# A change to a kernel

A Trainium2 kernel in raw Bass for eight cores. Each change is traced through the code before it is run; then its result is given, and at the end why.

## The inputs

From the reference program:

~~~python
kernel_name = 'mk_prb_d1_jaxref_2048_5848e3'
def setup_inputs(seed: int = 0):
    np.random.seed(seed)
    _w = jnp.asarray
    def _L0_attn_setup():
        import jax, jax.numpy as jnp
        import numpy as np
        HIDDEN = 2048
        NUM_HEADS = 16
        HEAD_DIM = HIDDEN // NUM_HEADS
        SCALE = HEAD_DIM ** (-0.5)
        key = jax.random.key(seed)
        ks = jax.random.split(key, 5)
        B, S = (2, 2048)
        init = HIDDEN ** (-0.5)
        return {'hidden_states': jax.random.normal(ks[0], (B, S, HIDDEN), dtype=jnp.float32), 'Wq': jax.random.normal(ks[1], (HIDDEN, HIDDEN), dtype=jnp.float32) * init, 'Wk': jax.random.normal(ks[2], (HIDDEN, HIDDEN), dtype=jnp.float32) * init, 'Wv': jax.random.normal(ks[3], (HIDDEN, HIDDEN), dtype=jnp.float32) * init, 'Wo': jax.random.normal(ks[4], (HIDDEN, HIDDEN), dtype=jnp.float32) * init}
    _L0_attn_in = _L0_attn_setup()
    def _L0_ffn_setup():
        import jax, jax.numpy as jnp
        import numpy as np
        B_, S, D = (4, 4096, 2048)
        OUT = 2048
        E, R = (8, 16)
        ALPHA = 32.0
        SCALING = ALPHA / R
        key = jax.random.key(seed)
        ks = jax.random.split(key, 6)
        x = jax.random.normal(ks[0], (B_, S, D), dtype=jnp.float32)
        W_base = jax.random.normal(ks[1], (OUT, D), dtype=jnp.float32) * D ** (-0.5)
        b_base = jax.random.normal(ks[2], (OUT,), dtype=jnp.float32) * 0.01
        router_W = jax.random.normal(ks[3], (E, D), dtype=jnp.float32) * D ** (-0.5)
        A = jax.random.normal(ks[4], (E, R, D), dtype=jnp.float32) * D ** (-0.5)
        Bw = jax.random.normal(ks[5], (E, OUT, R), dtype=jnp.float32) * 0.02
        return {'x': x, 'W_base': W_base, 'b_base': b_base, 'router_W': router_W, 'A': A, 'Bw': Bw}
    _L0_ffn_in = _L0_ffn_setup()
    _d = {
        "L0_attn_hidden_states": _L0_attn_in["hidden_states"],
        "L0_attn_Wq": _L0_attn_in["Wq"],
        "L0_attn_Wk": _L0_attn_in["Wk"],
        "L0_attn_Wv": _L0_attn_in["Wv"],
        "L0_attn_Wo": _L0_attn_in["Wo"],
        "L0_ffn_W_base": _L0_ffn_in["W_base"],
        "L0_ffn_b_base": _L0_ffn_in["b_base"],
        "L0_ffn_router_W": _L0_ffn_in["router_W"],
        "L0_ffn_A": _L0_ffn_in["A"],
        "L0_ffn_Bw": _L0_ffn_in["Bw"],
    }
    _x0 = _d["L0_attn_hidden_states"]
    _d["L0_attn_hidden_states"] = jax.random.normal(jax.random.fold_in(jax.random.key(seed), 1), (4, 2048, 2048), dtype=_x0.dtype)
    del _x0
    return _d
~~~

## The kernel

This version passes the check below. Parts that the changes do not touch are left out, as marked.

~~~python
import numpy as np
import ml_dtypes
import concourse.bass as bass
import concourse.mybir as mybir
from contextlib import ExitStack
from concourse.bass_utils import run_bass_kernel_spmd
F32 = mybir.dt.float32
BF16 = mybir.dt.bfloat16
AF = mybir.ActivationFunctionType
ALU = mybir.AluOpType
AX = mybir.AxisListType
D = 2048
S = 2048
SO = 1024
H = 16
E = 8
R = 16
NC_ = 16
TW = 256
NX = S // TW
XT = NC_ * TW
NT = S // 128
ER = E * R
AW = ER + E
WC = NC_ * 128
SCALE = 128.0 ** -0.5
SHIFT = -24.0
EPS = 1e-5
LAG = 3
NP = 5
BY_ROW = (5, 6, 7)
PRO = (("V", 0), ("V", 1), ("V", 2), ("V", 3), ("K", 0), ("Q", 0), ("V", 4), ("V", 5), ("V", 6), ("V", 7), ("K", 1),
       ("Q", 1), ("V", 8), ("V", 9), ("V", 10), ("V", 11), ("K", 2), ("V", 12), ("V", 13), ("V", 14), ("K", 3),
       ("V", 15))
def pro_evicted(m):
    n = sum(kind == "V" for kind, _ in PRO[:m + 1])
    return n, m + 1 - n
def slot_units(h):
    if h < 15:
        units = [("K", s, 16) for s in range(4)] + [("Q", s, 16) for s in range(2)]
        if h < 12:
            units += [("V", 4 * (h % 4) + i, 16) for i in range(4)]
        return units
    return [("A", t, 4) for t in range(8)] + [("B", 0, 16), ("T", 0, 2), ("B", 1, 16)]
def ticks_after(h, t):
    total = sum(u[2] for u in slot_units(h))
    steps = 15 if 12 <= h < 15 else 16
    return min(total, -(-total * (t + 1) // steps))
def units_ending(h, t):
    out, at = [], 0
    before = ticks_after(h, t - 1) if t > 0 else 0
    for i, u in enumerate(slot_units(h)):
        at += u[2]
        if before < at <= ticks_after(h, t):
            out.append(i)
    return out
UNITS_BEFORE = [sum(10 if k < 12 else 6 for k in range(h)) for h in range(16)]
def turn(h, t):
    return 16 * h + t + max(h - 1, 0) + (1 if h >= 1 and t >= 2 else 0)
def sum_turn(h):
    return 16 * (h + 1) + 2 + h if h < 15 else turn(15, 15) + 1
def build():
    nc = bass.Bass("TRN2", target_bir_lowering=False)
    x_d = nc.dram_tensor("x", [NX, 128, NC_, TW], F32, kind="ExternalInput").ap()
    wq_d = nc.dram_tensor("wq", [H, 128, WC], F32, kind="ExternalInput").ap()
    wk_d = nc.dram_tensor("wk", [H, 128, WC], F32, kind="ExternalInput").ap()
    wv_d = nc.dram_tensor("wv", [4, 4, 128, WC], F32, kind="ExternalInput").ap()
    wo_d = nc.dram_tensor("wo", [NC_, 128, WC], F32, kind="ExternalInput").ap()
    wb_d = nc.dram_tensor("wb", [NC_, 128, WC], F32, kind="ExternalInput").ap()
    aw_d = nc.dram_tensor("aw", [128, NC_ * AW], F32, kind="ExternalInput").ap()
    bw_d = nc.dram_tensor("bw", [ER, D], F32, kind="ExternalInput").ap()
    bb_d = nc.dram_tensor("bb", [128, NC_], F32, kind="ExternalInput").ap()
    eye_d = nc.dram_tensor("eye", [128, 128], BF16, kind="ExternalInput").ap()
    xt_d = nc.dram_tensor("xt", [len(BY_ROW), 128, 2, D], F32, kind="ExternalInput").ap()
    y_d = nc.dram_tensor("y", [D, SO], F32, kind="ExternalOutput").ap()
    with ExitStack() as top:
        EC = top.enter_context
        def sb(name, shape, dt):
            return EC(nc.sbuf_tensor(name, shape, dt))
        xn_s = sb("xn_s", [128, NX * XT], BF16)
        attn_s = sb("attn_s", [128, H * SO], BF16)
# ... lines 82 to 93 left out
        mean_s = sb("mean_s", [128, 128], BF16)
# ... lines 95 to 108 left out
        sq_s = attn_s[:, 0:2 * XT]
# ... lines 110 to 113 left out
        mb_s = scr[:, 6 * TW:8 * TW]
        rb_s = scr[:, 8 * TW:16 * TW]
        xt_s = (attn_s[:, 12 * 1024:16 * 1024], attn_s[:, XT:2 * XT])
        stg_s = v_s[:, 0:NT * 512].bitcast(F32)
        P0 = EC(nc.psum_tensor("P0", [128, 1024], F32))
        P1 = EC(nc.psum_tensor("P1", [128, 1024], F32))
        PAV = EC(nc.psum_tensor("PAV", [128, 1024], F32))
        PPJ = EC(nc.psum_tensor("PPJ", [128, 1024], F32))
        PS = (P0, P1)
        def bank(b):
            return (P0, P1, PAV, PPJ)[b // 2][:, (b % 2) * 512:(b % 2 + 1) * 512]
        def sem(name):
            return EC(nc.semaphore(name))
        d_x = [sem(f"d_x{i}") for i in range(2 * NX)]
        d_xt = [sem(f"d_xt{i}") for i in range(len(BY_ROW))]
        d_x2 = [sem(f"d_x2{i}") for i in range(4)]
        d_w0 = [sem(f"d_w0{i}") for i in range(2)]
        d_wv = [sem(f"d_wv{i}") for i in range(4)]
        d_wk = [sem(f"d_wk{i}") for i in range(2)]
        d_wq = [sem(f"d_wq{i}") for i in range(2)]
        d_wo = [sem(f"d_wo{i}") for i in range(8)]
        d_xr = [sem(f"d_xr{i}") for i in range(4)]
        d_y = [sem(f"d_y{i}") for i in range(4)]
        d_aw, d_bw, d_bb, d_eye = (sem(n) for n in ("d_aw", "d_bw", "d_bb", "d_eye"))
        s_bn, s_mv, s_dm, s_dr, s_c2, a_lt, a_rt, a_ac, a_mv = (
            sem(n) for n in ("s_bn", "s_mv", "s_dm", "s_dr", "s_c2", "a_lt", "a_rt", "a_ac", "a_mv"))
        s_const, s_mp, s_mean, s_cen, s_sp, s_r, s_kq, s_xn, s_ev, s_rt, s_coll, s_norm, s_y = (
            sem(n) for n in ("s_const", "s_mp", "s_mean", "s_cen", "s_sp", "s_r", "s_kq", "s_xn", "s_ev", "s_rt",
                             "s_coll", "s_norm", "s_y"))
        a_warm, a_sq, a_ln, a_rstd, a_ev, a_turn, a_rec = (
            sem(n) for n in ("a_warm", "a_sq", "a_ln", "a_rstd", "a_ev", "a_turn", "a_rec"))
        t_m1, t_m2, t_s1, t_s2, t_r, t_pro, t_unit, t_sc, t_av, t_sum, t_base, t_y = (
            sem(n) for n in ("t_m1", "t_m2", "t_s1", "t_s2", "t_r", "t_pro", "t_unit", "t_sc", "t_av", "t_sum",
                             "t_base", "t_y"))
        xn4 = xn_s[:].rearrange("p (t c k) -> p t c k", c=NC_, k=TW)
        def xslice(c, s):
            return xn4[:, 2 * s:2 * s + 2, c, :]
        def xtok(c, t):
            o = (t // 2) * XT + c * TW + (t % 2) * 128
            return xn_s[:, o:o + 128]
        def two(ap):
            return ap.rearrange("p (a b) -> p a b", b=TW)
        def wslot(i):
            return w_s[:, i * WC:(i + 1) * WC]
        def wk(h, c):
            return wslot(4 + 2 * (h % 2))[:, c * 128:(c + 1) * 128]
        def wq(h, c):
            return wslot(5 + 2 * (h % 2))[:, c * 128:(c + 1) * 128]
        def wv(c):
            return w_s[:, c * 512:(c + 1) * 512]
        def kbuf(h):
            return k_s[:, (h % 2) * S:(h % 2 + 1) * S]
        def qbuf(h):
            return q_s[:, (h % 2) * SO:(h % 2 + 1) * SO]
        def vbuf(g, t):
            o = ((g % 2) * NT + t) * 512
            return v_s[:, o:o + 512]
        def pbuf(i):
            return p_s[:, (i % NP) * SO:(i % NP + 1) * SO]
        def sumbuf(h):
            return sum_s[:, (h % 2) * SO:(h % 2 + 1) * SO]
        def ybank(u):
            return bank(((6, 7), (0, 1), (2, 3), (4, 5))[u // 2 % 4][u % 2])
        def xres(u):
            return stg_s[:, (u % 4) * 512:(u % 4 + 1) * 512]
        def yout(u):
            return stg_s[:, (4 + u % 4) * 512:(5 + u % 4) * 512]
        block = EC(nc.Block())
        @block.sync
        def _(e):
            e.dma_start(out=eye_s[:], in_=eye_d).then_inc(d_eye, 16)
            e.dma_start(out=bb_s[:], in_=bb_d).then_inc(d_bb, 16)
            for u in range(32):
                j, s = u // 2, u % 2
                if u == 0:
                    e.wait_ge(t_av, 16 * 12)
                if u >= 4:
                    e.wait_ge(s_y, u - 3)
                e.dma_start(out=two(xres(u)), in_=x_d[2 * s:2 * s + 2, :, j, :].rearrange("t p k -> p t k")
                            ).then_inc(d_xr[u % 4], 16)
        @block.gpsimd
        def _(e):
            def load_x(i):
                for half in range(2):
                    o = i * XT + half * (XT // 2)
                    e.dma_start(out=xn_s[:, o:o + XT // 2].rearrange("p (c k) -> p c k", k=TW),
                                in_=x_d[i, :, half * 8:half * 8 + 8, :]).then_inc(d_x[2 * i + half], 16)
            def load_wv(g):
                for part in range(4):
                    e.dma_start(out=wslot(part), in_=wv_d[g, part]).then_inc(d_wv[part], 16)
            def load_wkq(h):
                e.dma_start(out=wslot(4 + 2 * (h % 2)), in_=wk_d[h]).then_inc(d_wk[h % 2], 16)
                e.dma_start(out=wslot(5 + 2 * (h % 2)), in_=wq_d[h]).then_inc(d_wq[h % 2], 16)
            def load_wo(n):
                src = (wb_d, wo_d)[n % 2][n // 2]
                e.dma_start(out=wslot(n % 8), in_=src).then_inc(d_wo[n % 8], 16)
            load_x(0)
            load_x(1)
# ... lines 212 to 214 left out
            for part in range(1, 4):
                e.dma_start(out=wslot(part), in_=wv_d[0, part]).then_inc(d_wv[part], 16)
            load_wkq(0)
            for k in range(4):
                o = 2 * XT + k * (XT // 4)
                e.dma_start(out=xn_s[:, o:o + XT // 4].rearrange("p (c k) -> p c k", k=TW),
                            in_=x_d[2, :, 4 * k:4 * k + 4, :]).then_inc(d_x2[k], 16)
            load_x(3)
            load_x(4)
            for k, i in enumerate(BY_ROW):
# ... lines 225 to 257 left out
        def _(e):
# ... lines 259 to 263 left out
            e.memset(c_s[:, 2:3], 0.0).then_inc(s_const, 1)
            def xchunks(i, half):
                o = i * XT + half * (XT // 2)
                return xn_s[:, o:o + XT // 2].rearrange("p (c k) -> p c k", k=TW)
            def rows(buf, i):
                return buf[:, i * TW:(i + 1) * TW].unsqueeze(1).to_broadcast([128, NC_ // 2, TW])
            def mean_parts(i):
                e.wait_ge(t_m1, i - 2)
                if i >= 4:
                    e.wait_ge(t_m2, i)
                e.tensor_copy(mp_s[:, 0:TW], bank(0)[:, 0:TW]).then_inc(s_mp, 1)
                e.wait_ge(s_mp, 2 * i - 5)
                e.tensor_sub(mp_s[:, TW:2 * TW], bank(0)[:, 0:TW], mp_s[:, 0:TW]).then_inc(s_mp, 1)
            def centre(i):
                e.wait_ge(t_m2, i + 1)
                if i >= 2:
                    e.wait_ge(s_cen, 2 * i - 2)
                e.tensor_copy(mb_s[:, (i % 2) * TW:(i % 2 + 1) * TW], bank(1)[:, 0:TW]).then_inc(s_mean, 1)
                e.wait_ge(s_mean, i + 1)
                if i == 2:
                    for k in range(4):
                        part = xn_s[:, 2 * XT + k * (XT // 4):2 * XT + (k + 1) * (XT // 4)].rearrange(
                            "p (c k) -> p c k", k=TW)
                        e.tensor_sub(part, part, mb_s[:, 0:TW].unsqueeze(1).to_broadcast([128, 4, TW])
                                     ).then_inc(s_cen if k % 2 else s_c2, 1)
                    return
                for half in range(2):
                    if i in BY_ROW:
                        e.wait_ge(d_x[2 * i + half], 16)
                    e.tensor_sub(xchunks(i, half), xchunks(i, half), rows(mb_s, i % 2)).then_inc(s_cen, 1)
            def square_parts(i):
                e.wait_ge(t_s1, i + 1)
                if i >= 1:
                    e.wait_ge(t_s2, i)
                e.tensor_copy(sp_s[:, 0:TW], bank(2)[:, 0:TW]).then_inc(s_sp, 1)
                e.wait_ge(s_sp, 2 * i + 1)
                e.tensor_sub(sp_s[:, TW:2 * TW], bank(2)[:, 0:TW], sp_s[:, 0:TW]).then_inc(s_sp, 1)
            def by_token(i):
                e.wait_ge(t_r, i + 1)
                e.tensor_copy(r_s[:, 2 * i:2 * i + 2], bank(3)[:, TW:TW + 2]).then_inc(s_r, 1)
            def row_moments(i, k):
                n = BY_ROW.index(i)
                if k == 0:
                    e.wait_ge(d_xt[n], 16)
                if n >= 1:
                    e.wait_ge(s_mv, 2 * n)
                for j in range(4):
                    e.bn_stats(out=bn_s[:, (4 * k + j) * 6:(4 * k + j + 1) * 6],
                               in_=xt_s[n % 2][:, k * D + j * 512:k * D + (j + 1) * 512]).then_inc(s_bn, 1)
                e.wait_ge(s_bn, 8 * n + 4 * k + 4)
                o = 2 * (2 * n + k)
                e.bn_aggr(out=mv_s[:, o:o + 2], in_=bn_s[:, 24 * k:24 * k + 24]).then_inc(s_mv, 1)
# ... lines 316 to 331 left out
            def evict_kq(kind, s):
                m = PRO.index((kind, s))
                e.wait_ge(t_pro, m + 1)
                e.wait_ge(a_rstd, 2 * s + 2)
                dst = kbuf(0) if kind == "K" else qbuf(0)
                e.tensor_mul(dst[:, s * 512:(s + 1) * 512], bank(4 + m % 4), rb_s[:, s * 512:(s + 1) * 512]
                             ).then_inc(s_kq, 1)
            def scale(i):
                e.wait_ge(t_pro, (6, 6, 12, 12, 17, 17, 22, 22)[i])
                e.wait_ge(a_rstd, i + 1)
                if i not in BY_ROW:
                    e.wait_ge(a_sq, 2 * i + 2)
                e.wait_ge(s_cen, 2 * i + 2)
                for half in range(2):
                    e.tensor_mul(xchunks(i, half), xchunks(i, half), rows(rb_s, i)).then_inc(s_xn, 1)
            centre(0)
            centre(1)
            square_parts(0)
            square_parts(1)
            by_token(0)
            by_token(1)
            evict_kq("K", 0)
            evict_kq("Q", 0)
            centre(2)
            mean_parts(3)
            centre(3)
            square_parts(2)
            mean_parts(4)
            by_token(2)
            square_parts(3)
            centre(4)
# ... lines 363 to 385 left out
            def collapse(g):
                h, t = g // 16, g % 16
                e.wait_ge(a_turn, turn(h, t) + 1)
                if t == 0:
                    if h >= 2:
                        e.wait_ge(t_sum, h - 1)
                    e.tensor_copy(sumbuf(h), pbuf(g)).then_inc(s_coll, 1)
                else:
                    e.wait_ge(s_coll, g)
                    e.tensor_add(sumbuf(h), sumbuf(h), pbuf(g)).then_inc(s_coll, 1)
            def normalise(h):
                e.wait_ge(a_rec, h + 1)
                e.wait_ge(t_av, 16 * (h + 1))
                e.tensor_mul(attn_s[:, h * SO:(h + 1) * SO], PAV[:], rec_s[:]).then_inc(s_norm, 1)
# ... lines 400 to 441 left out
            for u in range(31):
                j = u // 2
                e.wait_ge(t_y, u + 1)
                e.wait_ge(d_xr[u % 4], 16 * (u // 4 + 1))
                if u >= 4:
                    e.wait_ge(d_y[u % 4], 16 * (u // 4))
                e.scalar_tensor_tensor(yout(u), ybank(u), bb_s[:, j:j + 1], xres(u),
                                       ALU.add, ALU.add).then_inc(s_y, 1)
            for half in range(2):
                part = slice(half * TW, (half + 1) * TW)
                e.wait_ge(t_y, 32 + half)
                if half == 0:
                    e.wait_ge(d_xr[3], 16 * 8)
                    e.wait_ge(d_y[3], 16 * 7)
                e.scalar_tensor_tensor(yout(31)[:, part], ybank(31 + half)[:, 0:TW], bb_s[:, 15:16],
                                       xres(31)[:, part], ALU.add, ALU.add).then_inc(s_y, 1)
        @block.scalar
        def _(e):
            e.wait_ge(s_const, 1)
            e.activation(warm_s[:], c_s[:, 2:3], AF.Exp, bias=c_s[:, 2:3]).then_inc(a_warm, 1)
            def square(i):
                for half in range(2):
                    e.wait_ge(s_cen, 2 * i + half + 1)
                    if i >= 2:
                        e.wait_ge(t_s1, i - 1)
                    o, q = i * XT + half * (XT // 2), (i % 2) * XT + half * (XT // 2)
                    e.activation(sq_s[:, q:q + XT // 2], xn_s[:, o:o + XT // 2], AF.Square,
                                 bias=c_s[:, 2:3]).then_inc(a_sq, 1)
            def rstd(i):
                e.wait_ge(t_s2, i + 1)
                if i >= 1:
                    e.wait_ge(a_rstd, i)
                e.activation(ln_s, bank(3)[:, 0:TW], AF.Ln, bias=c_s[:, 1:2]).then_inc(a_ln, 1)
                e.wait_ge(a_ln, i + 1)
                e.activation(rb_s[:, i * TW:(i + 1) * TW], ln_s, AF.Exp, bias=c_s[:, 2:3],
                             scale=-0.5).then_inc(a_rstd, 1)
            def last_row_moments():
                rows, o = xt_s[0][:, D:2 * D], 2 * (2 * 2 + 1)
                e.wait_ge(d_xt[2], 16)
                e.activation(rows, rows, AF.Copy, accum_out=ac_s[:, 0:1]).then_inc(a_ac, 1)
                e.wait_ge(a_ac, 1)
                e.activation(mv_s[:, o:o + 1], ac_s[:, 0:1], AF.Copy, scale=1.0 / D).then_inc(a_ac, 1)
                e.activation(ac_s[:, 1:2], ac_s[:, 0:1], AF.Copy, scale=-1.0 / D).then_inc(a_ac, 1)
                e.wait_ge(a_ac, 3)
                e.activation(rows, rows, AF.Square, bias=ac_s[:, 1:2], accum_out=ac_s[:, 2:3]).then_inc(a_ac, 1)
                e.wait_ge(a_ac, 4)
                e.activation(mv_s[:, o + 1:o + 2], ac_s[:, 2:3], AF.Copy, scale=1.0 / D).then_inc(a_mv, 1)
            def row_rstd(i):
                n = BY_ROW.index(i)
                e.wait_ge(s_mv, 2 * n + 1 if i == 7 else 2 * n + 2)
                if i == 7:
                    e.wait_ge(a_mv, 1)
                if n >= 1:
                    e.wait_ge(a_rt, n)
                e.activation(lt_s[:], mv_s[:, 4 * n:4 * n + 4].rearrange("p (k v) -> p k v", v=2)[:, :, 1], AF.Ln,
                             bias=c_s[:, 1:2]).then_inc(a_lt, 1)
                e.wait_ge(a_lt, n + 1)
                e.activation(r_s[:, 2 * i:2 * i + 2], lt_s[:], AF.Exp, bias=c_s[:, 2:3], scale=-0.5).then_inc(a_rt, 1)
            def spread_rstd(i):
                e.wait_ge(t_s2, i + 1)
                e.activation(rb_s[:, i * TW:(i + 1) * TW], bank(2)[:, 0:TW], AF.Copy).then_inc(a_rstd, 1)
            def evict_v(*tiles):
                for t in tiles:
                    m = PRO.index(("V", t))
                    e.wait_ge(t_pro, m + 1)
                    if t // 2 not in BY_ROW:
                        e.wait_ge(s_r, t // 2 + 1)
                    else:
                        e.wait_ge(a_rt, BY_ROW.index(t // 2) + 1)
                    e.activation(vbuf(0, t), bank(4 + m % 4), AF.Copy, scale=r_s[:, t:t + 1]).then_inc(a_ev, 1)
# ... lines 512 to 535 left out
            def recip(h):
                e.wait_ge(t_sum, h + 1)
                if h >= 1:
                    e.wait_ge(s_norm, h)
                e.activation(rec_s[:], PS[sum_turn(h) % 2][:], AF.Ln, bias=c_s[:, 2:3]).then_inc(a_turn, 1)
                e.wait_ge(a_turn, sum_turn(h) + 1)
                e.activation(rec_s[:], rec_s[:], AF.Exp, bias=c_s[:, 2:3], scale=-1.0).then_inc(a_rec, 1)
# ... lines 543 to 567 left out
        def _(e):
            e.wait_ge(s_const, 1)
            def quarter(out, c):
                return out[32 * (c % 4):32 * (c % 4) + 32, 0:TW]
            def spin(n):
                for _ in range(n):
                    e.matmul(bank(7)[:, 0:128], lhsT=ones_s[:], rhs=ones_s[:], start=True, stop=True)
            def mean_whole(i):
                if i >= 1:
                    e.wait_ge(s_mean, i)
                for c in range(NC_):
                    if i == 1 and c == 8:
                        spin(20)
                    if i == 2 and c % 4 == 0:
                        e.wait_ge(d_x2[c // 4], 16)
                    if i < 2 and c % 8 == 0:
                        e.wait_ge(d_x[2 * i + c // 8], 16)
                    last = e.matmul(bank(1)[:, 0:TW], lhsT=mean_s[:], rhs=xn4[:, i, c, :],
                                    start=(c == 0), stop=(c == NC_ - 1))
                last.then_inc(t_m2, 1)
            def mean_parts(i):
                if i >= 4:
                    e.wait_ge(s_mp, 2)
                for c in range(NC_):
                    if c % 8 == 0:
                        e.wait_ge(d_x[2 * i + c // 8], 16)
                    last = e.matmul(quarter(bank(0), c), lhsT=mean_s[:, 0:32], rhs=xn4[:, i, c, :],
                                    start=(c < 4), stop=(c >= NC_ - 4), tile_position=(0, 32 * (c % 4)))
                last.then_inc(t_m1, 1)
            def mean(i):
                e.wait_ge(s_mean, i)
                for k in range(2):
                    e.wait_ge(s_mp, 2 * (i - 3) + k + 1)
                    last = e.matmul(bank(1)[:, 0:TW], lhsT=comb_s[:], rhs=mp_s[:, k * TW:(k + 1) * TW],
                                    start=(k == 0), stop=(k == 1))
                last.then_inc(t_m2, 1)
            def square_parts(i):
                if i >= 1:
                    e.wait_ge(s_sp, 2 * i)
                for c in range(NC_):
                    if c % 8 == 0:
                        e.wait_ge(a_sq, 2 * i + c // 8 + 1)
                    o = (i % 2) * XT + c * TW
                    last = e.matmul(quarter(bank(2), c), lhsT=mean_s[:, 0:32], rhs=sq_s[:, o:o + TW],
                                    start=(c < 4), stop=(c >= NC_ - 4), tile_position=(0, 32 * (c % 4)))
                last.then_inc(t_s1, 1)
            def variance(i):
                if i >= 1:
                    e.wait_ge(a_ln, i)
                    e.wait_ge(s_r, i)
                for k in range(2):
                    e.wait_ge(s_sp, 2 * i + k + 1)
                    last = e.matmul(bank(3)[:, 0:TW], lhsT=comb_s[:], rhs=sp_s[:, k * TW:(k + 1) * TW],
                                    start=(k == 0), stop=(k == 1))
                last.then_inc(t_s2, 1)
            def by_token(i):
                e.wait_ge(a_rstd, i + 1)
                for k in range(2):
                    o = i * TW + k * 128
                    last = e.matmul(bank(3)[:, TW + k:TW + k + 1], lhsT=rb_s[0:1, o:o + 128], rhs=ones_s[0:1, 0:1],
                                    start=True, stop=True)
                last.then_inc(t_r, 1)
            def spread(i):
                n = BY_ROW.index(i)
                e.wait_ge(s_mean, i)
                e.wait_ge(s_dm, 2 * n + 2)
                e.matmul(bank(1)[:, 0:TW], lhsT=ones_s[:], rhs=dm_s[:], start=True, stop=True).then_inc(t_m2, 1)
                if n == 0:
                    e.wait_ge(s_sp, 10)
                else:
                    e.wait_ge(a_rstd, i)
                e.wait_ge(s_dr, 2 * n + 2)
                e.matmul(bank(2)[:, 0:TW], lhsT=ones_s[:], rhs=dr_s[:], start=True, stop=True).then_inc(t_s2, 1)
            def pro_bank(m):
                if m >= 4:
                    v, kq = pro_evicted(m - 4)
                    if PRO[m - 4][0] == "V":
                        e.wait_ge(a_ev, v)
                    else:
                        e.wait_ge(s_kq, kq)
                return bank(4 + m % 4)
            def pro_v(t):
                out = pro_bank(PRO.index(("V", t)))
                for c in range(NC_):
                    if t in (4, 5) and c % 8 == 0:
                        e.wait_ge(s_c2, c // 8 + 1)
                    if t in (4, 5) and c % 8 == 4:
                        e.wait_ge(s_cen, 5 + c // 8)
                    if t not in (4, 5) and c % 8 == 0:
                        e.wait_ge(s_cen, 2 * (t // 2) + c // 8 + 1)
                    last = e.matmul(out, lhsT=xtok(c, t), rhs=wv(c), start=(c == 0), stop=(c == NC_ - 1))
                    if c == NC_ - 1:
                        last.then_inc(t_pro, 1)
                    if c == 7:
                        yield
            def pro_kq(kind, s):
                out = pro_bank(PRO.index((kind, s)))
                e.wait_ge(s_cen, 4 * s + 4)
                w = wk if kind == "K" else wq
                for c in range(NC_):
                    last = e.matmul(two(out), lhsT=w(0, c), rhs=xslice(c, s), start=(c == 0), stop=(c == NC_ - 1))
                    if c == NC_ - 1:
                        last.then_inc(t_pro, 1)
                    if c == 7:
                        yield
            def both(unit):
                for _ in unit:
                    pass
# ... lines 676 to 705 left out
            both(pro_kq("K", 0))
            by_token(1)
            e.wait_ge(d_wq[0], 16)
            both(pro_kq("Q", 0))
            mean_whole(2)
            both(pro_v(4))
            mean_parts(3)
            unit = pro_v(5)
            next(unit)
            mean(3)
            both(unit)
            square_parts(2)
            unit = pro_v(6)
            next(unit)
            variance(2)
            both(unit)
            mean_parts(4)
            unit = pro_v(7)
            next(unit)
# ... lines 725 to 758 left out
            def base(j, s, out):
                n = 2 * j
                e.wait_ge(d_wo[n % 8], 16 * (n // 8 + 1))
                for c in range(NC_):
                    last = e.matmul(two(out), lhsT=wslot(n % 8)[:, c * 128:(c + 1) * 128], rhs=xslice(c, s),
                                    start=(c == 0), stop=False)
                    if c == NC_ - 1 and s == 1:
                        last.then_inc(t_base, 1)
                    yield
            def fill(h):
                for i, (kind, idx, _) in enumerate(slot_units(h)):
                    n = UNITS_BEFORE[h] + (8 if kind == "T" else i)
                    if kind == "B":
                        e.wait_ge(s_ev, UNITS_BEFORE[15] + 7 + 2 * idx)
                        yield from base(0, idx, ybank(idx))
                        continue
# ... lines 775 to 779 left out
                    if kind == "K":
                        if idx == 0:
                            e.wait_ge(d_wk[(h + 1) % 2], 16 * ((h + 1) // 2 + 1))
                        if h == 0:
                            e.wait_ge(s_xn, 4 * idx + 4)
                        for c in range(NC_):
                            last = e.matmul(two(out), lhsT=wk(h + 1, c), rhs=xslice(c, idx),
                                            start=(c == 0), stop=(c == NC_ - 1))
                            if c == NC_ - 1:
                                last.then_inc(t_unit, 1)
                            yield
                    if kind == "Q":
                        if idx == 0:
                            e.wait_ge(d_wq[(h + 1) % 2], 16 * ((h + 1) // 2 + 1))
                        for c in range(NC_):
                            last = e.matmul(two(out), lhsT=wq(h + 1, c), rhs=xslice(c, idx),
                                            start=(c == 0), stop=(c == NC_ - 1))
                            if c == NC_ - 1:
                                last.then_inc(t_unit, 1)
                            yield
                    if kind == "V":
                        if idx == 0:
                            for part in range(4):
                                e.wait_ge(d_wv[part], 16 * (h // 4 + (1 if part == 0 else 2)))
                        for c in range(NC_):
                            last = e.matmul(out, lhsT=xtok(c, idx), rhs=wv(c), start=(c == 0), stop=(c == NC_ - 1))
# ... lines 806 to 828 left out
            def scores(h, t):
                if t == 0:
                    if h == 0:
                        e.wait_ge(s_kq, 6)
                        e.wait_ge(s_mean, NX)
                    else:
                        e.wait_ge(s_ev, UNITS_BEFORE[h - 1] + 6)
                if turn(h, t) == 1:
# ... lines 837 to 859 left out
            def row_sums(h):
                e.wait_ge(s_coll, 16 * (h + 1))
                e.wait_ge(a_turn, sum_turn(h) - 1)
                for s in range(2):
                    last = e.matmul(PS[sum_turn(h) % 2][:, s * 512:(s + 1) * 512], lhsT=ones_s[:],
                                    rhs=sumbuf(h)[:, s * 512:(s + 1) * 512], start=True, stop=True)
                last.then_inc(t_sum, 1)
# ... lines 867 to 911 left out
            for half in range(2):
                e.wait_ge(s_y, 24 + half)
                out = ybank(31 + half)[:, 0:TW]
                o = SO - 2 * TW + half * TW
                for c in range(NC_):
                    e.matmul(out, lhsT=wslot(30 % 8)[:, c * 128:(c + 1) * 128], rhs=xn4[:, 2 + half, c, :],
                             start=(c == 0), stop=False)
                e.matmul(out, lhsT=bw_s[:, 15 * 128:16 * 128], rhs=ht_s[:, o:o + TW], start=False, stop=False)
                for h in range(H):
                    last = e.matmul(out, lhsT=wslot(31 % 8)[:, h * 128:(h + 1) * 128],
# ... lines 922 to 924 left out
def _heads(w):
    w = np.asarray(w, np.float32).reshape(NC_, 128, NC_, 128)
    return np.ascontiguousarray(w.transpose(0, 3, 2, 1)).reshape(NC_, 128, WC)
def kernel(L0_attn_hidden_states, L0_attn_Wq, L0_attn_Wk, L0_attn_Wv,
# ... lines 929 to 931 left out
    B = x.shape[0]
# ... lines 933 to 947 left out
    for core in range(2 * B):
        b, g = divmod(core, 2)
        seq = np.roll(x[b], -g * SO, axis=0)
        m = dict(shared)
        m["xt"] = np.ascontiguousarray(np.stack([seq[i * TW:(i + 1) * TW].reshape(2, 128, D).transpose(1, 0, 2)
                                                 for i in BY_ROW]))
        m["x"] = np.ascontiguousarray(seq.reshape(NX, TW, NC_, 128).transpose(0, 3, 2, 1))
        in_maps.append(m)
    nc = build()
    res = run_bass_kernel_spmd(nc, in_maps, core_ids=list(range(2 * B)))
    out = np.empty((B, S, D), dtype=np.float32)
    for core in range(2 * B):
# ... lines 960 to 963 left out
~~~

## The check

Each version is built for the chip and then run in the instruction-level simulator with its race detector on. The run must end, and the outputs must be finite and agree with the reference within bounds. A version can fail by a data race, a semaphore race, a deadlock, NaN or inf, wrong values, a read of memory that it has not written, or a refusal by the build. The simulator fills memory that was never written with NaN and refuses most reads of bytes that still belong to an earlier tile.

## Change 1, to the kernel above

~~~diff
--- before.py
+++ after.py
@@ -28,6 +28,7 @@
 EPS = 1e-5
 LAG = 3
 NP = 5
+SPLIT = (2, 3)
 BY_ROW = (5, 6, 7)
 PRO = (("V", 0), ("V", 1), ("V", 2), ("V", 3), ("K", 0), ("Q", 0), ("V", 4), ("V", 5), ("V", 6), ("V", 7), ("K", 1),
        ("Q", 1), ("V", 8), ("V", 9), ("V", 10), ("V", 11), ("K", 2), ("V", 12), ("V", 13), ("V", 14), ("K", 3),
@@ -55,13 +56,15 @@
             out.append(i)
     return out
 UNITS_BEFORE = [sum(10 if k < 12 else 6 for k in range(h)) for h in range(16)]
+def means_before(i):
+    return i + sum(k < i for k in SPLIT)
 def turn(h, t):
     return 16 * h + t + max(h - 1, 0) + (1 if h >= 1 and t >= 2 else 0)
 def sum_turn(h):
     return 16 * (h + 1) + 2 + h if h < 15 else turn(15, 15) + 1
 def build():
     nc = bass.Bass("TRN2", target_bir_lowering=False)
-    x_d = nc.dram_tensor("x", [NX, 128, NC_, TW], F32, kind="ExternalInput").ap()
+    x_d = nc.dram_tensor("x", [NX, 128, XT], F32, kind="ExternalInput").ap()
     wq_d = nc.dram_tensor("wq", [H, 128, WC], F32, kind="ExternalInput").ap()
     wk_d = nc.dram_tensor("wk", [H, 128, WC], F32, kind="ExternalInput").ap()
     wv_d = nc.dram_tensor("wv", [4, 4, 128, WC], F32, kind="ExternalInput").ap()
@@ -126,7 +129,6 @@
             return EC(nc.semaphore(name))
         d_x = [sem(f"d_x{i}") for i in range(2 * NX)]
         d_xt = [sem(f"d_xt{i}") for i in range(len(BY_ROW))]
-        d_x2 = [sem(f"d_x2{i}") for i in range(4)]
         d_w0 = [sem(f"d_w0{i}") for i in range(2)]
         d_wv = [sem(f"d_wv{i}") for i in range(4)]
         d_wk = [sem(f"d_wk{i}") for i in range(2)]
@@ -147,12 +149,19 @@
                              "t_base", "t_y"))
         xn4 = xn_s[:].rearrange("p (t c k) -> p t c k", c=NC_, k=TW)
         def xslice(c, s):
+            if s == 1:
+                return xn_s[:, 2 * XT:4 * XT].rearrange("p (t c k) -> p t c k", c=NC_, k=128)[:, :, c, :]
             return xn4[:, 2 * s:2 * s + 2, c, :]
+        def pair(buf, o, c):
+            return buf[:, o:o + XT].rearrange("p (t c k) -> p t c k", c=NC_, k=128)[:, :, c, :]
         def xtok(c, t):
+            if t // 2 in SPLIT:
+                o = t * (XT // 2) + c * 128
+                return xn_s[:, o:o + 128]
             o = (t // 2) * XT + c * TW + (t % 2) * 128
             return xn_s[:, o:o + 128]
-        def two(ap):
-            return ap.rearrange("p (a b) -> p a b", b=TW)
+        def two(ap, s=0):
+            return ap.rearrange("p (a b) -> p a b", b=128 if s == 1 else TW)
         def wslot(i):
             return w_s[:, i * WC:(i + 1) * WC]
         def wk(h, c):
@@ -189,15 +198,21 @@
                     e.wait_ge(t_av, 16 * 12)
                 if u >= 4:
                     e.wait_ge(s_y, u - 3)
-                e.dma_start(out=two(xres(u)), in_=x_d[2 * s:2 * s + 2, :, j, :].rearrange("t p k -> p t k")
-                            ).then_inc(d_xr[u % 4], 16)
+                if s == 0:
+                    src = x_d[0:2, :, j * TW:(j + 1) * TW].rearrange("t p k -> p t k")
+                    e.dma_start(out=two(xres(u)), in_=src).then_inc(d_xr[u % 4], 16)
+                else:
+                    for i in SPLIT:
+                        src = x_d[i].rearrange("p (h w) -> p h w", h=2)[:, :, j * 128:(j + 1) * 128]
+                        dst = xres(u)[:, (i - 2) * TW:(i - 1) * TW].rearrange("p (h k) -> p h k", h=2)
+                        e.dma_start(out=dst, in_=src).then_inc(d_xr[u % 4], 16)
         @block.gpsimd
         def _(e):
             def load_x(i):
                 for half in range(2):
                     o = i * XT + half * (XT // 2)
-                    e.dma_start(out=xn_s[:, o:o + XT // 2].rearrange("p (c k) -> p c k", k=TW),
-                                in_=x_d[i, :, half * 8:half * 8 + 8, :]).then_inc(d_x[2 * i + half], 16)
+                    e.dma_start(out=xn_s[:, o:o + XT // 2], in_=x_d[i, :, half * (XT // 2):(half + 1) * (XT // 2)]
+                                ).then_inc(d_x[2 * i + half], 16)
             def load_wv(g):
                 for part in range(4):
                     e.dma_start(out=wslot(part), in_=wv_d[g, part]).then_inc(d_wv[part], 16)
@@ -215,10 +230,7 @@
             for part in range(1, 4):
                 e.dma_start(out=wslot(part), in_=wv_d[0, part]).then_inc(d_wv[part], 16)
             load_wkq(0)
-            for k in range(4):
-                o = 2 * XT + k * (XT // 4)
-                e.dma_start(out=xn_s[:, o:o + XT // 4].rearrange("p (c k) -> p c k", k=TW),
-                            in_=x_d[2, :, 4 * k:4 * k + 4, :]).then_inc(d_x2[k], 16)
+            load_x(2)
             load_x(3)
             load_x(4)
             for k, i in enumerate(BY_ROW):
@@ -264,33 +276,37 @@
             e.memset(c_s[:, 2:3], 0.0).then_inc(s_const, 1)
             def xchunks(i, half):
                 o = i * XT + half * (XT // 2)
+                if i in SPLIT:
+                    return xn_s[:, o:o + XT // 2].rearrange("p (c k) -> p c k", k=128)
                 return xn_s[:, o:o + XT // 2].rearrange("p (c k) -> p c k", k=TW)
             def rows(buf, i):
                 return buf[:, i * TW:(i + 1) * TW].unsqueeze(1).to_broadcast([128, NC_ // 2, TW])
+            def token_rows(buf, t, n):
+                return buf[:, t * 128:(t + 1) * 128].unsqueeze(1).to_broadcast([128, n, 128])
             def mean_parts(i):
-                e.wait_ge(t_m1, i - 2)
-                if i >= 4:
-                    e.wait_ge(t_m2, i)
+                e.wait_ge(t_m1, 1)
                 e.tensor_copy(mp_s[:, 0:TW], bank(0)[:, 0:TW]).then_inc(s_mp, 1)
-                e.wait_ge(s_mp, 2 * i - 5)
+                e.wait_ge(s_mp, 1)
                 e.tensor_sub(mp_s[:, TW:2 * TW], bank(0)[:, 0:TW], mp_s[:, 0:TW]).then_inc(s_mp, 1)
             def centre(i):
-                e.wait_ge(t_m2, i + 1)
-                if i >= 2:
-                    e.wait_ge(s_cen, 2 * i - 2)
+                e.wait_ge(t_m2, means_before(i) + 1)
+                if i >= 4:
+                    e.wait_ge(s_cen, 2 * i)
                 e.tensor_copy(mb_s[:, (i % 2) * TW:(i % 2 + 1) * TW], bank(1)[:, 0:TW]).then_inc(s_mean, 1)
-                e.wait_ge(s_mean, i + 1)
-                if i == 2:
-                    for k in range(4):
-                        part = xn_s[:, 2 * XT + k * (XT // 4):2 * XT + (k + 1) * (XT // 4)].rearrange(
-                            "p (c k) -> p c k", k=TW)
-                        e.tensor_sub(part, part, mb_s[:, 0:TW].unsqueeze(1).to_broadcast([128, 4, TW])
-                                     ).then_inc(s_cen if k % 2 else s_c2, 1)
-                    return
+                e.wait_ge(s_mean, means_before(i) + 1)
                 for half in range(2):
                     if i in BY_ROW:
                         e.wait_ge(d_x[2 * i + half], 16)
                     e.tensor_sub(xchunks(i, half), xchunks(i, half), rows(mb_s, i % 2)).then_inc(s_cen, 1)
+            def centre_tokens(t):
+                e.wait_ge(t_m2, t - 1)
+                e.wait_ge(s_cen, 4)
+                e.tensor_copy(mb_s[:, (t % 4) * 128:(t % 4 + 1) * 128], bank(1)[:, 0:128]).then_inc(s_mean, 1)
+                e.wait_ge(s_mean, t - 1)
+                for k in range(2):
+                    o = t * (XT // 2) + k * (XT // 4)
+                    part = xn_s[:, o:o + XT // 4].rearrange("p (c k) -> p c k", k=128)
+                    e.tensor_sub(part, part, token_rows(mb_s, t % 4, 8)).then_inc(s_cen if k else s_c2, 1)
             def square_parts(i):
                 e.wait_ge(t_s1, i + 1)
                 if i >= 1:
@@ -343,7 +359,8 @@
                     e.wait_ge(a_sq, 2 * i + 2)
                 e.wait_ge(s_cen, 2 * i + 2)
                 for half in range(2):
-                    e.tensor_mul(xchunks(i, half), xchunks(i, half), rows(rb_s, i)).then_inc(s_xn, 1)
+                    by = token_rows(rb_s, 2 * i + half, NC_) if i in SPLIT else rows(rb_s, i)
+                    e.tensor_mul(xchunks(i, half), xchunks(i, half), by).then_inc(s_xn, 1)
             centre(0)
             centre(1)
             square_parts(0)
@@ -351,11 +368,12 @@
             by_token(0)
             by_token(1)
             evict_kq("K", 0)
+            centre_tokens(4)
             evict_kq("Q", 0)
-            centre(2)
-            mean_parts(3)
-            centre(3)
+            centre_tokens(5)
+            centre_tokens(6)
             square_parts(2)
+            centre_tokens(7)
             mean_parts(4)
             by_token(2)
             square_parts(3)
@@ -442,7 +460,7 @@
             for u in range(31):
                 j = u // 2
                 e.wait_ge(t_y, u + 1)
-                e.wait_ge(d_xr[u % 4], 16 * (u // 4 + 1))
+                e.wait_ge(d_xr[u % 4], 16 * (1 + u % 2) * (u // 4 + 1))
                 if u >= 4:
                     e.wait_ge(d_y[u % 4], 16 * (u // 4))
                 e.scalar_tensor_tensor(yout(u), ybank(u), bb_s[:, j:j + 1], xres(u),
@@ -451,7 +469,7 @@
                 part = slice(half * TW, (half + 1) * TW)
                 e.wait_ge(t_y, 32 + half)
                 if half == 0:
-                    e.wait_ge(d_xr[3], 16 * 8)
+                    e.wait_ge(d_xr[3], 32 * 8)
                     e.wait_ge(d_y[3], 16 * 7)
                 e.scalar_tensor_tensor(yout(31)[:, part], ybank(31 + half)[:, 0:TW], bb_s[:, 15:16],
                                        xres(31)[:, part], ALU.add, ALU.add).then_inc(s_y, 1)
@@ -578,16 +596,19 @@
                 for c in range(NC_):
                     if i == 1 and c == 8:
                         spin(20)
-                    if i == 2 and c % 4 == 0:
-                        e.wait_ge(d_x2[c // 4], 16)
-                    if i < 2 and c % 8 == 0:
+                    if c % 8 == 0:
                         e.wait_ge(d_x[2 * i + c // 8], 16)
                     last = e.matmul(bank(1)[:, 0:TW], lhsT=mean_s[:], rhs=xn4[:, i, c, :],
                                     start=(c == 0), stop=(c == NC_ - 1))
                 last.then_inc(t_m2, 1)
+            def mean_tokens(t):
+                e.wait_ge(s_mean, t - 2)
+                e.wait_ge(d_x[t], 16)
+                for c in range(NC_):
+                    last = e.matmul(bank(1)[:, 0:128], lhsT=mean_s[:], rhs=xtok(c, t),
+                                    start=(c == 0), stop=(c == NC_ - 1))
+                last.then_inc(t_m2, 1)
             def mean_parts(i):
-                if i >= 4:
-                    e.wait_ge(s_mp, 2)
                 for c in range(NC_):
                     if c % 8 == 0:
                         e.wait_ge(d_x[2 * i + c // 8], 16)
@@ -595,9 +616,9 @@
                                     start=(c < 4), stop=(c >= NC_ - 4), tile_position=(0, 32 * (c % 4)))
                 last.then_inc(t_m1, 1)
             def mean(i):
-                e.wait_ge(s_mean, i)
+                e.wait_ge(s_mean, means_before(i))
                 for k in range(2):
-                    e.wait_ge(s_mp, 2 * (i - 3) + k + 1)
+                    e.wait_ge(s_mp, k + 1)
                     last = e.matmul(bank(1)[:, 0:TW], lhsT=comb_s[:], rhs=mp_s[:, k * TW:(k + 1) * TW],
                                     start=(k == 0), stop=(k == 1))
                 last.then_inc(t_m2, 1)
@@ -608,7 +629,10 @@
                     if c % 8 == 0:
                         e.wait_ge(a_sq, 2 * i + c // 8 + 1)
                     o = (i % 2) * XT + c * TW
-                    last = e.matmul(quarter(bank(2), c), lhsT=mean_s[:, 0:32], rhs=sq_s[:, o:o + TW],
+                    out, src = quarter(bank(2), c), sq_s[:, o:o + TW]
+                    if i in SPLIT:
+                        out, src = out.rearrange("p (a b) -> p a b", b=128), pair(sq_s, (i % 2) * XT, c)
+                    last = e.matmul(out, lhsT=mean_s[:, 0:32], rhs=src,
                                     start=(c < 4), stop=(c >= NC_ - 4), tile_position=(0, 32 * (c % 4)))
                 last.then_inc(t_s1, 1)
             def variance(i):
@@ -629,7 +653,7 @@
                 last.then_inc(t_r, 1)
             def spread(i):
                 n = BY_ROW.index(i)
-                e.wait_ge(s_mean, i)
+                e.wait_ge(s_mean, means_before(i))
                 e.wait_ge(s_dm, 2 * n + 2)
                 e.matmul(bank(1)[:, 0:TW], lhsT=ones_s[:], rhs=dm_s[:], start=True, stop=True).then_inc(t_m2, 1)
                 if n == 0:
@@ -649,11 +673,11 @@
             def pro_v(t):
                 out = pro_bank(PRO.index(("V", t)))
                 for c in range(NC_):
-                    if t in (4, 5) and c % 8 == 0:
-                        e.wait_ge(s_c2, c // 8 + 1)
-                    if t in (4, 5) and c % 8 == 4:
-                        e.wait_ge(s_cen, 5 + c // 8)
-                    if t not in (4, 5) and c % 8 == 0:
+                    if t // 2 in SPLIT and c == 0:
+                        e.wait_ge(s_c2, t - 3)
+                    if t // 2 in SPLIT and c == 8:
+                        e.wait_ge(s_cen, t + 1)
+                    if t // 2 not in SPLIT and c % 8 == 0:
                         e.wait_ge(s_cen, 2 * (t // 2) + c // 8 + 1)
                     last = e.matmul(out, lhsT=xtok(c, t), rhs=wv(c), start=(c == 0), stop=(c == NC_ - 1))
                     if c == NC_ - 1:
@@ -665,7 +689,7 @@
                 e.wait_ge(s_cen, 4 * s + 4)
                 w = wk if kind == "K" else wq
                 for c in range(NC_):
-                    last = e.matmul(two(out), lhsT=w(0, c), rhs=xslice(c, s), start=(c == 0), stop=(c == NC_ - 1))
+                    last = e.matmul(two(out, s), lhsT=w(0, c), rhs=xslice(c, s), start=(c == 0), stop=(c == NC_ - 1))
                     if c == NC_ - 1:
                         last.then_inc(t_pro, 1)
                     if c == 7:
@@ -706,18 +730,23 @@
             both(pro_kq("K", 0))
             by_token(1)
             e.wait_ge(d_wq[0], 16)
-            both(pro_kq("Q", 0))
-            mean_whole(2)
-            both(pro_v(4))
-            mean_parts(3)
+            unit = pro_kq("Q", 0)
+            next(unit)
+            mean_tokens(4)
+            both(unit)
+            unit = pro_v(4)
+            next(unit)
+            mean_tokens(5)
+            both(unit)
             unit = pro_v(5)
             next(unit)
-            mean(3)
+            mean_tokens(6)
             both(unit)
             square_parts(2)
             unit = pro_v(6)
             next(unit)
             variance(2)
+            mean_tokens(7)
             both(unit)
             mean_parts(4)
             unit = pro_v(7)
@@ -760,7 +789,7 @@
                 n = 2 * j
                 e.wait_ge(d_wo[n % 8], 16 * (n // 8 + 1))
                 for c in range(NC_):
-                    last = e.matmul(two(out), lhsT=wslot(n % 8)[:, c * 128:(c + 1) * 128], rhs=xslice(c, s),
+                    last = e.matmul(two(out, s), lhsT=wslot(n % 8)[:, c * 128:(c + 1) * 128], rhs=xslice(c, s),
                                     start=(c == 0), stop=False)
                     if c == NC_ - 1 and s == 1:
                         last.then_inc(t_base, 1)
@@ -783,7 +812,7 @@
                         if h == 0:
                             e.wait_ge(s_xn, 4 * idx + 4)
                         for c in range(NC_):
-                            last = e.matmul(two(out), lhsT=wk(h + 1, c), rhs=xslice(c, idx),
+                            last = e.matmul(two(out, idx), lhsT=wk(h + 1, c), rhs=xslice(c, idx),
                                             start=(c == 0), stop=(c == NC_ - 1))
                             if c == NC_ - 1:
                                 last.then_inc(t_unit, 1)
@@ -792,7 +821,7 @@
                         if idx == 0:
                             e.wait_ge(d_wq[(h + 1) % 2], 16 * ((h + 1) // 2 + 1))
                         for c in range(NC_):
-                            last = e.matmul(two(out), lhsT=wq(h + 1, c), rhs=xslice(c, idx),
+                            last = e.matmul(two(out, idx), lhsT=wq(h + 1, c), rhs=xslice(c, idx),
                                             start=(c == 0), stop=(c == NC_ - 1))
                             if c == NC_ - 1:
                                 last.then_inc(t_unit, 1)
@@ -830,7 +859,7 @@
                 if t == 0:
                     if h == 0:
                         e.wait_ge(s_kq, 6)
-                        e.wait_ge(s_mean, NX)
+                        e.wait_ge(s_mean, means_before(NX))
                     else:
                         e.wait_ge(s_ev, UNITS_BEFORE[h - 1] + 6)
                 if turn(h, t) == 1:
@@ -914,8 +943,8 @@
                 out = ybank(31 + half)[:, 0:TW]
                 o = SO - 2 * TW + half * TW
                 for c in range(NC_):
-                    e.matmul(out, lhsT=wslot(30 % 8)[:, c * 128:(c + 1) * 128], rhs=xn4[:, 2 + half, c, :],
-                             start=(c == 0), stop=False)
+                    e.matmul(out.rearrange("p (a b) -> p a b", b=128), lhsT=wslot(30 % 8)[:, c * 128:(c + 1) * 128],
+                             rhs=pair(xn_s, (2 + half) * XT, c), start=(c == 0), stop=False)
                 e.matmul(out, lhsT=bw_s[:, 15 * 128:16 * 128], rhs=ht_s[:, o:o + TW], start=False, stop=False)
                 for h in range(H):
                     last = e.matmul(out, lhsT=wslot(31 % 8)[:, h * 128:(h + 1) * 128],
@@ -951,7 +980,10 @@
         m = dict(shared)
         m["xt"] = np.ascontiguousarray(np.stack([seq[i * TW:(i + 1) * TW].reshape(2, 128, D).transpose(1, 0, 2)
                                                  for i in BY_ROW]))
-        m["x"] = np.ascontiguousarray(seq.reshape(NX, TW, NC_, 128).transpose(0, 3, 2, 1))
+        tiles = np.ascontiguousarray(seq.reshape(NX, TW, NC_, 128).transpose(0, 3, 2, 1)).reshape(NX, 128, XT)
+        for i in SPLIT:
+            tiles[i] = tiles[i].reshape(128, NC_, 2, 128).transpose(0, 2, 1, 3).reshape(128, XT)
+        m["x"] = tiles
         in_maps.append(m)
     nc = build()
     res = run_bass_kernel_spmd(nc, in_maps, core_ids=list(range(2 * B)))
~~~

### Trace

1. The diff in order.
 - `SPLIT`, `means_before`: new counts of mean passes.
 - `x_d` becomes [NX, 128, XT]; `d_x2` is dropped.
 - `xslice`, `pair`, `xtok`, `two`: tiles 2 and 3 are now stored as [token half][chunk][128].
 - Sync loads: odd u uses two DMAs on `d_xr[u % 4]`.
 - Gpsimd `load_x` is flat, and `load_x(2)` replaces the four quarter loads.
 - Vector: `xchunks`, `token_rows`, `mean_parts`, `centre`, `centre_tokens`, `scale`, and the prologue order; semaphores `s_mean`, `s_cen`, `s_c2`, `s_mp`, banks 0 and 1, `mb_s`.
 - Vector tail: `d_xr` thresholds.
 - Tensor: `mean_whole`, `mean_tokens`, `mean_parts`, `mean`, `square_parts`, `spread`, `pro_v`, `pro_kq`, prologue order, `base`, `fill`, `scores`, the last-unit tail.
 - Host: tiles 2 and 3 are permuted.

2. Layout. The host turns (128, 16, 2, 128) into (128, 2, 16, 128), so a split tile holds token half h, chunk c at h*2048 + c*128. `xtok(3, 5)` gives 5*2048 + 384 = 10624, which is tile 2 (base 8192), half 1, chunk 3. `xslice(c, 1)` spans four halves as [128, 4, 128], and `two(out, 1)` is [128, 4, 128] in token order. Addresses agree.

3. Residual loads. For odd u, each i in (2, 3) reads [128, 2, 128] at column j*128 in each half and writes `xres(u)[:, (i - 2) * TW : ...]` as [128, 2, 128]. Can the two DMAs meet a wait early? The reader waits 16*2*(u//4+1): u=1 gives 32, u=3 gives 32, u=29 gives 256; the tail waits 32*8 = 256 for u=31. Each is the full total of everything issued so far, and the slot's next pair is issued only after `s_y` reaches u-3. The full sum cannot be met by a partial set. Even u keeps 16*(u//4+1).

4. Mean counts. Tensor `t_m2`: tiles 0 and 1 make 2, tokens 4 to 7 make 3 to 6. `centre_tokens(4)` waits 3, `centre_tokens(7)` waits 6. `mean_tokens(t)` waits `s_mean` t-2: 2 for t=4, 5 for t=7, the copy out of bank 1 for the preceding mean. `centre(4)` waits `t_m2` 7 = 4+2+1, and `mean(4)` waits `s_mean` 6. `spread(5)` waits 7. Bank 1 is handed over each time.

5. `mb_s` reuse. `centre_tokens` writes columns 0, 128, 256, 384 for t=4..7 after `s_cen` 4, when both earlier tiles are subtracted. `centre(4)` waits `s_cen` 8, which is four whole-tile increments plus one from each of tokens 4 to 7. The Vector queue is strict FIFO, so the `s_c2` part of each token comes ahead of its `s_cen` part. `centre(5)` waits 10. Satisfiable and sufficient.

6. `mean_parts` now runs only for tile 4 among the printed calls: `t_m1` 1, `s_mp` 1 then 2, and `mean(4)` waits 1 and 2. The removed `t_m2` and `s_mp` waits guarded the reuse of `mp_s` and bank 0 after tile 3, which no longer uses them.

7. Deadlock by order. Tensor: `mean_tokens(4)` inside Q0, `mean_tokens(5)` inside V4 after `s_c2` 1, `mean_tokens(6)` inside V5 after `s_c2` 2, `square_parts(2)`, then V6's first half after `s_c2` 3, `variance(2)`, `mean_tokens(7)`. Vector: tokens 4, evict Q0, tokens 5, tokens 6, `square_parts(2)`, tokens 7. V4's second half needs `s_cen` 5, given by token 4. Vector's `square_parts(2)` needs `t_s1` 3, which Tensor issues ahead of V6. No printed cycle.

8. `pro_v` on split tiles: t=4 waits `s_c2` 1 and, at c=8, `s_cen` 5; t=7 waits `s_c2` 4 and `s_cen` 8. The parts are chunks 0 to 7 and 8 to 15 of that token, so each wait covers its bytes.

9. Squares. Scalar's `square(2)` is unchanged: half 0 waits `s_cen` 5 and writes `sq_s` columns 0..2047; half 1 waits `s_cen` 6 and writes 2048..4095, with `a_sq` going to 5 then 6. For tile 2 those halves are now token 4 and token 5, all chunks each. The input side is right: `s_cen` 5 is token 4 complete, 6 is token 5 complete.

10. Does Tensor's `square_parts(2)` wait for what it reads? The kept line is `if c % 8 == 0: e.wait_ge(a_sq, 2 * i + c // 8 + 1)`, so c=0 waits 5 and c=8 waits 6. The new source is `pair(sq_s, (i % 2) * XT, c)`, which is `[:, :, c, :]` of [2, 16, 128]. At c=0 it reads columns 0..127 and 2048..2175; at c=7, 896..1023 and 2944..3071. Columns from 2048 up belong to half 1, whose completion is `a_sq` 6. The matmuls for c=0..7 therefore read half 1 after a wait on half 0 only.

11. Could another wait cover half 1? Immediately before, Tensor finishes V5, whose c=8 waits `s_cen` 6, the same event that lets Scalar begin half 1. `mean_tokens(6)` waits `s_mean` 4 and `d_x[6]`, neither a Scalar event. `square_parts(2)` first waits `s_sp` 4, from tiles 0 and 1. V5's bank is PRO index 7, so it waits `a_ev` 4, the eviction of V3. Scalar's prologue order is left out; only a `square(2)` placed wholly ahead of evicting V3 would give a chain. V3's eviction needs `s_r` 2 and `t_pro` 4, available much earlier. No printed line provides the order.

12. For tile 3, c=0 waits `a_sq` 7 and reads half 1 of slot 1, completed at 8. The mismatch has the same form; its surroundings are partly left out. The stale contents would be squares of an earlier tile, finite numbers, so a wrong variance is the consequence, after the ordering fault itself.

13. Remaining places. `scale` uses `token_rows(rb_s, 2 * i + half, NC_)`: for i=2, half=1, columns 640..767, with 16 chunks of 128, matching `xchunks`. `pro_kq` for s=1 waits `s_cen` 8, every split token. The tail uses `pair(xn_s, (2 + half) * XT, c)` with the output viewed as [128, 2, 128]. `quarter` viewed as [32, 2, 128] stays inside one bank on the same partitions. These hold.

14. Weighing. The layout, mean counters, residual loads and order close. The fault is in `square_parts`: the operand now spans both squared halves while the wait still releases it after the first. Scalar writes and Tensor reads the same SBUF bytes with nothing printed ordering them. A race detector would meet this ahead of the value comparison. The forecast is a data race, with the unseen Scalar order as the only escape.

Verdict before the run: it fails with a data race (chance of passing: 7 in 100).

### Result

The version failed with a data race.

~~~text
RaceCondition: Single-core race (core 0)
READ(attn_s) without proper synchronization with prior op WRITE(attn_s) which is Activation instruction #15, but this READ is only synchronized with Activation instructions through #14.
Prior Instruction I-1934 : ACT Activation out=[dt.bfloat16@attn_s_set+2048:[[16384, 128], [1, 2048]]] in=[dt.bfloat16@xn_s_set+10240:[[32768, 128], [1, 2048]], dt.float32@c_s_set+2:[[3, 128], [1, 1]], 1, 0] func=ActivationFunctionType.Square  update:S[a_sq]++1
Current Instruction I-3513 :  PE Matmult out=[dt.float32@P1_set:[[1024, 32], [1, 256]]] in=[dt.bfloat16@attn_s_set:[[16384, 128], [2048, 2], [1, 128]], dt.bfloat16@mean_s_set:[[128, 128], [1, 32]]] start_tensor_calc=True stop_tensor_calc=False tile_size=(128, 32) tile_position=(0, 0) 
  F
~~~

## Trying a fix

Step 10 found this. Activation #15 is `square(2)` half 1, writing `attn_s` from 2048; the Matmult's [2048, 2] source reads it after `a_sq` 5, which covers only #14. Tile 2 needs `a_sq` 2 * i + 2 before c=0; the same line changes the wait of step 12's tile 3 too.

~~~diff
--- before.py
+++ after.py
@@ -628,5 +628,5 @@
                 for c in range(NC_):
                     if c % 8 == 0:
-                        e.wait_ge(a_sq, 2 * i + c // 8 + 1)
+                        e.wait_ge(a_sq, 2 * i + (2 if i in SPLIT else c // 8 + 1))
                     o = (i % 2) * XT + c * TW
                     out, src = quarter(bank(2), c), sq_s[:, o:o + TW]
~~~

At c=0, tile 2 now waits for `a_sq` 6 and tile 3 for 8, so both halves are written before either is read. These counts were already awaited at c=8, and Scalar needs only `s_cen` and an earlier `t_s1` to reach them, so no cycle should arise. The remaining risk is a second fault hidden by the first, in left-out Scalar or Gpsimd lines or in the reordered prologue; the printed counts agree, so a pass is likely. Chance of passing: 88 in 100.

The patched version passed the check.

The pass confirms that the wait at c=0 closes the reported race, and that no second fault lay behind it in the simulator; the patched version was not run on a chip. The patch cures the fault and keeps the token-half layout. It gives up the start of the squares' matmuls for tile 2 while Scalar still writes half 1, an overlap that this operand does not allow at c=0. The tile 3 part was not tested alone. The try's sentence that Scalar needs only `s_cen` and an earlier `t_s1` is too narrow: `square` waits for these two, but Scalar must also get through the work ahead of it in its queue, whose order is in left-out lines. The patch adds no cycle for another reason: the matmuls for c=0..7 signal nothing, and Tensor already had to wait for the same `a_sq` count at c=8.

## Why change 1 failed

The deciding rule comes from the code and the message: with no drain or barrier between, as here, a wait must cover every producer of the bytes read, and a count that stands for one half does not cover an operand that spans both.

In the earlier passing kernel the source `sq_s[:, o:o + TW]` kept chunks 0..7 inside half 0, so the same wait was enough.

A chip is exposed too, since the Trainium skill's architecture page says engines run independently and calls unsynchronised access a real hazard; stale squares there were not run.

The trace in hindsight. The forecast of a data race was right, and step 10 decided it.

Step 11 left one doubt on Scalar's unprinted order; the report settles that nothing there orders half 1 before the read.

Step 12's twin for tile 3, 7 against 8, is not in the message. Its wait is changed by the same line, so the patched version does not have it. The stale finite values that step 12 expects were not run.

The patched version differs only in that wait, so the closings on residual loads, mean counts and the prologue order in steps 3, 4 and 7 stand in the simulator.

To carry over. When a layout change makes one operand span pieces that were finished one after another, recheck each staged wait against the last piece the operand touches, not against the old loop-index-to-piece mapping.
